# A change to a kernel

A Trainium2 kernel in Tile for eight cores. Each change is traced through the code before it is run; then its result is given, and at the end why.

## The inputs

From the reference program:

~~~python
kernel_name = 'mk_xattn_ffn_d1_seqx_r4_d8befa'
~~~

The reference program's inputs, by name, type and shape, before any split over the cores:

~~~text
x: bfloat16 [8, 256, 512]
ctx_2048: bfloat16 [8, 256, 512]
L0_xattn_time_decay: bfloat16 [512]
L0_xattn_time_first: bfloat16 [512]
L0_ffn_gate_w: bfloat16 [8, 512]
L0_ffn_w1: bfloat16 [8, 512, 2048]
L0_ffn_b1: bfloat16 [8, 2048]
L0_ffn_w2: bfloat16 [8, 2048, 512]
L0_ffn_b2: bfloat16 [8, 512]
~~~

## The kernel

This version passes the check below.

~~~python
import concourse.bass as bass
import concourse.tile as tile
from concourse import mybir
from concourse.masks import make_identity
from concourse.libnrt import get_dma_mask_from_physical, logical_to_physical_core_id, PhysicalAddress
F32 = mybir.dt.float32
BF16 = mybir.dt.bfloat16
F16 = mybir.dt.float16
U32 = mybir.dt.uint32
ACT = mybir.ActivationFunctionType
ALU = mybir.AluOpType
AX = mybir.AxisListType
EPS = 1e-5
UMAX = 75.0
SHIFT = 38.0
PRE = 3
W1_CHUNKS = [[(3, 2), (5, 3), (8, 4), (12, 4)], [(3, 5), (8, 4), (12, 4)]]
TINY = 1e-12
N_ENG = 8
PIECES = [(0, 0, 512), (1, 0, 256), (1, 256, 128), (1, 384, 128)]
AREAS = [(0, 0, 512, (0,)), (1, 0, 256, (1,)), (1, 256, 256, (2, 3))]
def input_shard_spec():
    m = ("core_a", "core_b", "hbm")
    return {"x": (m, None, None), "ctx_2048": (m, None, None)}
def _engines(mask, n):
    bits = [e for e in range(16) if mask >> e & 1][:n]
    assert len(bits) == n
    return sum(1 << e for e in bits)
class Pinned:
    def __init__(self, tc, eng):
        self.tc, self.eng = tc, eng
    def __getattr__(self, name):
        f = getattr(self.eng, name)
        return lambda *a, **k: self.tc.keep_in_program_order(f(*a, **k))
def kernel(tc, ins, outs):
    nc = tc.nc
    x, ctx = ins["x"], ins["ctx_2048"]
    td, tf = ins["L0_xattn_time_decay"], ins["L0_xattn_time_first"]
    gw, w1, b1 = ins["L0_ffn_gate_w"], ins["L0_ffn_w1"], ins["L0_ffn_b1"]
    w2, b2 = ins["L0_ffn_w2"], ins["L0_ffn_b2"]
    out = outs[0]
    with tc.sbuf_pool(name="sb", bufs=1) as sb, tc.sbuf_pool(name="wk", bufs=2) as wk:
        every = sb.tile([1, 8, 8], F32, name="every")
        gat = [sb.tile([128, 8, n], BF16, name=f"gat{i}") for i, (_, _, n, _) in enumerate(AREAS)]
        with tc.collective(
            replica_groups=[list(range(8))],
            shared_outs=[every[:], *[t[:] for t in gat]],
            sems=6,
        ) as cc:
            body(tc, nc, cc, sb, wk, every, gat, x, ctx, td, tf, gw, w1, b1, w2, b2, out)
def body(tc, nc, cc, sb, wk, every, gat, x, ctx, td, tf, gw, w1, b1, w2, b2, out):
    P = 128
    xt = sb.tile([P, 2, 512], BF16, name="xt")
    vt = sb.tile([P, 2, 512], BF16, name="vt")
    tdu = sb.tile([8, P], BF16, name="tdu")
    gwt = sb.tile([8, 512], BF16, name="gwt")
    b1t = sb.tile([P, P], BF16, name="b1t")
    pre = sb.tile([P, 8, 4, PRE * P], BF16, name="pre")
    xv = x[0].rearrange("(a p) c -> p a c", p=P)
    nc.sync.dma_start(out=xt[:, 0], in_=xv[:, 0])
    nc.scalar.dma_start(out=xt[:, 1], in_=xv[:, 1])
    nc.scalar.preload_act_table_set("natural_log_exp_and_others")
    nc.sync.dma_start(out=tdu[0:4, :], in_=td.rearrange("(g p) -> g p", p=P))
    nc.scalar.dma_start(out=tdu[4:8, :], in_=tf.rearrange("(g p) -> g p", p=P))
    nc.sync.dma_start(out=vt[:], in_=ctx[0].rearrange("(a p) c -> p a c", p=P))
    nc.sync.dma_start(out=gwt[:], in_=gw[:, :])
    nc.sync.dma_start(out=b1t[:], in_=b1.rearrange("e (f p) -> (e f) p", p=P))
    for e in range(8):
        nc.sync.dma_start(
            out=pre[:, e], in_=w1[e, :, 0 : PRE * P].rearrange("(kc p) f -> p kc f", p=P)
        )
    V, S, G_, T = (Pinned(tc, e) for e in (nc.vector, nc.scalar, nc.gpsimd, nc.tensor))
    idb = sb.tile([P, P], BF16, name="idb")
    make_identity(nc, idb[:])
    idh = sb.tile([P, P], F16, name="idh")
    V.tensor_copy(idh[:], idb[:])
    eps = sb.tile([P, 1], F32, name="eps")
    V.memset(eps[:], EPS)
    ones = sb.tile([P, P], BF16, name="ones")
    V.memset(ones[:], 1.0)
    h_tok = sb.tile([P, 2, 512], F32, name="h_tok")
    hnT = sb.tile([P, 4, 256], BF16, name="hnT")
    L = sb.tile([P, 2, 8], F32, name="L")
    b1T = sb.tile([P, P], F32, name="b1T")
    sel = sb.tile([1, 8], U32, name="sel")
    with tc.psum_pool(name="ps1", bufs=1) as ps1:
        AB = sb.tile([P, 4, 2, 257], BF16, name="AB")
        G_.memset(AB[:, :, 1, 0:1], TINY)
        st = sb.tile([P, 2, 6], F32, name="st")
        mv = sb.tile([P, 2, 2], F32, name="mv")
        rstd = sb.tile([P, 2], F32, name="rstd")
        xn = sb.tile([P, 2, 512], F16, name="xn")
        for a in range(2):
            V.bn_stats(st[:, a], xt[:, a])
        for a in range(2):
            V.bn_aggr(mv[:, a], st[:, a])
        xT = ps1.tile([P, 4, 256], BF16, name="xT", tag="xT")
        vT = ps1.tile([P, 4, 256], BF16, name="vT", tag="vT")
        xS = sb.tile([P, 4, 256], BF16, name="xS")
        vS = sb.tile([P, 4, 256], BF16, name="vS")
        tdT = ps1.tile([P, 8], BF16, name="tdT", tag="hL")
        for a in range(2):
            for g in range(4):
                T.transpose(xT[:, g, a * P : (a + 1) * P], xt[:, a, g * P : (g + 1) * P], idb[:])
        T.transpose(tdT[:], tdu[:], idb[0:8, 0:8])
        def v_in(g):
            for a in range(2):
                T.transpose(vT[:, g, a * P : (a + 1) * P], vt[:, a, g * P : (g + 1) * P], idb[:])
        for g in range(4):
            v_in(g)
        S.activation(rstd[:], mv[:, :, 1], ACT.Ln, bias=eps[:])
        S.activation(rstd[:], rstd[:], ACT.Exp, scale=-0.5)
        V.tensor_copy(xS[:, 0:2], xT[:, 0:2])
        par = sb.tile([P, 4], F32, name="par")
        V.tensor_scalar(par[:], tdT[:, 4:8], -UMAX, UMAX, ALU.max, ALU.min)
        V.tensor_copy(xS[:, 2:4], xT[:, 2:4])
        eu = sb.tile([P, 4], F32, name="eu")
        S.activation(eu[:], par[:], ACT.Exp)
        D = [sb.tile([P, P], BF16, name=f"D{g}") for g in range(4)]
        dec = sb.tile([P, 4], F32, name="dec")
        S.activation(dec[:], tdT[:, 0:4], ACT.Exp)
        S.activation(dec[:], dec[:], ACT.Exp, scale=-1.0)
        nmr = sb.tile([P, 1], F32, name="nmr")
        G_.tensor_scalar(nmr[:], mv[:, 1, 0:1], rstd[:, 1:2], -1.0, ALU.mult, ALU.mult)
        for a, g in ((0, 0), (1, 0), (0, 1)):
            c = slice(g * 256, g * 256 + 256)
            V.tensor_scalar(
                xn[:, a, c], xt[:, a, c], mv[:, a, 0:1], rstd[:, a : a + 1], ALU.subtract, ALU.mult
            )
        S.activation(
            xn[:, 1, 256:512], xt[:, 1, 256:512], ACT.Identity, bias=nmr[:], scale=rstd[:, 1:2]
        )
        for g in range(4):
            G_.tensor_scalar(D[g][:], idb[:], eu[:, g : g + 1], None, ALU.mult)
        ru = sb.tile([P, 4], F32, name="ru")
        V.tensor_scalar(ru[:], par[:], 0.0, None, ALU.max)
        for i in range(2):
            S.copy(vS[:, 2 * i : 2 * i + 2], vT[:, 2 * i : 2 * i + 2])
        kT, k_pair = [], []
        yT = sb.tile([P, 4, 256], BF16, name="yT")
        gT = sb.tile([P, 4, 16], BF16, name="gT")
        st2 = sb.tile([P, 2, 2, 6], F32, name="st2")
        M = sb.tile([P, 4], F32, name="M")
        bia = sb.tile([P, 4], F32, name="bia")
        F1 = sb.tile([P, 4, 256], BF16, name="F1")
        t1 = sb.tile([P, 4, 256], BF16, name="t1")
        nS = sb.tile([P, 3, 256], BF16, name="nS")
        r = sb.tile([P, 4, 256], BF16, name="r")
        lden = sb.tile([P, 4, 256], F32, name="lden")
        def early(n, tag):
            e = ps1.tile([P, 512], F32, name="early", tag=tag)
            for _ in range(n):
                T.matmul(e[:], idb[:], xt[:, 0], start=True, stop=True)
        def k_in(g):
            if g == 2:
                k23 = ps1.tile([P, 2, 256], F16, name="k23", tag="hK0")
                kT.extend((k23[:, 0], k23[:, 1]))
                k_pair.append(k23)
            if g < 2:
                kT.append(ps1.tile([P, 256], F16, name=f"kT{g}", tag=f"kT{g}")[:])
            for a in range(2):
                T.transpose(kT[g][:, a * P : (a + 1) * P], xn[:, a, g * P : (g + 1) * P], idh[:])
        def k_max(g):
            V.reduce_max(M[:, g : g + 1], kT[g], axis=AX.X, negate=True)
        def k_bias(g, n=1):
            V.scalar_tensor_tensor(
                bia[:, g : g + n], M[:, g : g + n], SHIFT, ru[:, g : g + n], ALU.add, ALU.subtract
            )
        def k_exp(g):
            S.activation(F1[:, g], kT[g], ACT.Exp, bias=bia[:, g : g + 1])
            if g == 2:
                G_.tensor_scalar(AB[:, :, 0, 0:1], vS[:, :, 0:1], TINY, None, ALU.mult)
            if g == 3:
                G_.tensor_tensor(g32[:], gTb[:], gmS[:].to_broadcast([P, 4, 8]), ALU.subtract)
                G_.tensor_copy(gT[:, :, 0:8], g32[:])
                G_.tensor_tensor(gT[:, :, 8:16], g32[:], gT[:, :, 0:8], ALU.subtract)
            G_.tensor_tensor(t1[:, g], F1[:, g], vS[:, g], ALU.mult)
        def scan(g, i, src):
            V.tensor_tensor_scan(
                AB[:, g, i, 1:257], dec[:, g : g + 1].to_broadcast([P, 256]), src[:, g], 0.0, ALU.mult, ALU.add
            )
        def sum2(dst, g, i, src):
            T.matmul(dst[:], idb[:], AB[:, g, i, 0:256], start=True, stop=False)
            T.matmul(dst[:], D[g][:], src[:, g], start=False, stop=True)
        def den(g):
            d = ps1.tile([P, 256], F32, name=f"den{g}", tag=("xT", "hL")[g % 2])
            sum2(d, g, 1, F1)
            S.activation(lden[:, g], d[:], ACT.Ln)
        def inv(g):
            S.activation(r[:, g], lden[:, g], ACT.Exp, scale=-1.0)
        def num(g):
            n = ps1.tile([P, 256], F32, name=f"num{g}", tag=("m1", "vT")[g % 2])
            sum2(n, g, 0, t1)
            return n
        def y_pool(g, n):
            S.copy(nS[:, g], n[:])
            G_.tensor_tensor(yT[:, g], nS[:, g], r[:, g], ALU.mult)
        def logit(src, g, first=False, last=False, halves=(0, 1)):
            for a in halves:
                T.matmul(
                    ST[:, a], src[:, g, a * P : (a + 1) * P], gT[:, g],
                    start=(first and a == 0), stop=(last and a == 1),
                )
        def h_add(g, halves=(0, 1)):
            for a in halves:
                T.matmul(
                    (hK, hX)[g // 2][a][:, g % 2 * P : (g % 2 + 1) * P],
                    yT[:, g, a * P : (a + 1) * P], idb[:], start=False, stop=(g % 2 == 1),
                )
        def x_part(i, tag):
            h = [ps1.tile([P, 256], F32, name=f"h{i}{a}", tag=f"{tag}{a}") for a in range(2)]
            for a in range(2):
                T.matmul(h[a][:], idb[:], xt[:, a, i * 256 : (i + 1) * 256], start=True, stop=False)
            return h
        def early(n, tag):
            e = ps1.tile([P, 512], F32, name="early", tag=tag)
            for _ in range(n):
                T.matmul(e[:], idb[:], xt[:, 0], start=True, stop=True)
        k_in(0)
        k_in(1)
        gP = ps1.tile([P, 4, 8], BF16, name="gP", tag="m1")
        for g in range(4):
            T.transpose(gP[:, g], gwt[:, g * P : (g + 1) * P], idb[0:8, 0:8])
        k_in(2)
        k_in(3)
        early(1, "xT")
        gTb = sb.tile([P, 4, 8], BF16, name="gTb")
        S.copy(gTb[:], gP[:])
        k_max(0)
        k_bias(0)
        k_max(1)
        V.reduce_max(M[:, 2:4], k_pair[0][:], axis=AX.X, negate=True)
        k_bias(1)
        k_exp(0)
        k_exp(1)
        gm = ps1.tile([P, 8], F32, name="gm", tag="m1")
        for g in range(4):
            T.matmul(gm[:], ones[:], gTb[:, g], start=(g == 0), stop=(g == 3))
        b1P = ps1.tile([P, P], BF16, name="b1P", tag="hL")
        T.transpose(b1P[:], b1t[:], idb[:])
        early(1, "xT")
        early(1, "xT")
        scan(0, 1, F1)
        k_bias(2, 2)
        gmS = sb.tile([P, 1, 8], F32, name="gmS")
        g32 = sb.tile([P, 4, 8], F32, name="g32")
        S.mul(gmS[:, 0], gm[:], 1.0 / 512)
        S.copy(b1T[:], b1P[:])
        k_exp(2)
        den(0)
        early(1, "hL")
        scan(0, 0, t1)
        inv(0)
        k_exp(3)
        n0 = num(0)
        y_pool(0, n0)
        scan(1, 1, F1)
        den(1)
        inv(1)
        hK = x_part(0, "hK")
        scan(1, 0, t1)
        n1 = num(1)
        y_pool(1, n1)
        hX = x_part(1, "kT")
        scan(2, 1, F1)
        den(2)
        inv(2)
        scan(3, 1, F1)
        den(3)
        inv(3)
        scan(2, 0, t1)
        n2 = num(2)
        ST = ps1.tile([P, 2, 16], F32, name="ST", tag="xT")
        for g in range(4):
            logit(xS, g, first=(g == 0))
        h_add(0)
        scan(3, 0, t1)
        h_add(1)
        n3 = num(3)
        V.tensor_tensor(yT[:, 2], n2[:], r[:, 2], ALU.mult)
        V.bn_stats(st2[:, 0, 0], hK[0][:])
        logit(yT, 0)
        logit(yT, 1)
        h_add(2)
        for a in range(2):
            c = slice(a * P, (a + 1) * P)
            V.tensor_tensor(yT[:, 3, c], n3[:, c], r[:, 3, c], ALU.mult)
            h_add(3, (a,))
        V.bn_stats(st2[:, 1, 0], hK[1][:])
        S.copy(h_tok[:, 0, 0:256], hK[0][:])
        logit(yT, 2)
        logit(yT, 3, last=True)
        for a in range(2):
            V.bn_stats(st2[:, a, 1], hX[a][:])
        warm = ps1.tile([P, PRE * P], F32, name="warm", tag="hL")
        def spin(e):
            T.matmul(warm[:], idb[:], pre[:, e, 0, :], start=True, stop=True)
        mv2 = sb.tile([P, 2, 2], F32, name="mv2")
        rs2 = sb.tile([P, 2], F32, name="rs2")
        stS = sb.tile([P, 2, 16], F32, name="stS")
        S.copy(stS[:], ST[:])
        S.copy(h_tok[:, 0, 256:512], hX[0][:])
        Lr = sb.tile([P, 2, 8], F32, name="Lr")
        G_.tensor_tensor(Lr[:], stS[:, :, 0:8], stS[:, :, 8:16], ALU.add)
        for a in range(2):
            V.bn_aggr(mv2[:, a], st2[:, a])
        S.activation(rs2[:], mv2[:, :, 1], ACT.Ln, bias=eps[:])
        S.activation(rs2[:], rs2[:], ACT.Exp, scale=-0.5)
        ls = ps1.tile([1, 8], F32, name="ls", tag="m1")
        for a in range(2):
            T.matmul(ls[:], rs2[:, a : a + 1], Lr[:, a], start=(a == 0), stop=(a == 1))
        for a in range(2):
            G_.tensor_scalar(L[:, a], Lr[:, a], rs2[:, a : a + 1], None, ALU.mult)
        hn = sb.tile([P, 2, 512], BF16, name="hn")
        def hn_part(c):
            V.tensor_scalar(
                hn[:, 0, c * 256 : (c + 1) * 256], h_tok[:, 0, c * 256 : (c + 1) * 256], mv2[:, 0, 0:1], rs2[:, 0:1],
                ALU.subtract, ALU.mult,
            )
        nmr2 = sb.tile([P, 1], F32, name="nmr2")
        V.scalar_tensor_tensor(nmr2[:], mv2[:, 1, 0:1], -1.0, rs2[:, 1:2], ALU.mult, ALU.mult)
        mine = sb.tile([1, 8], F32, name="mine")
        V.tensor_copy(mine[:], ls[:])
        for c in range(2):
            hn_part(c)
            S.activation(
                hn[:, 1, c * 256 : (c + 1) * 256], (hK, hX)[c][1][:], ACT.Identity, bias=nmr2[:], scale=rs2[:, 1:2]
            )
        inc = cc.remote_dma_broadcast_einops(
            every[:], mine[:], remote_sem=cc.sems[0], repeat="R p f -> S p R f", local_sem=cc.sems[5]
        )
        cc.wait_inc(
            cc.sems[5], nc.gpsimd.remote_dma_broadcast_local_sem_inc,
            acquire_for_writing=[mine[:]], block_collective=True,
        )
        cc.wait_inc(cc.sems[0], inc, acquire=[every[:]])
        hnP = [ps1.tile([P, 2, 256], BF16, name=f"hnP{i}", tag=t) for i, t in enumerate(("vT", "m1"))]
        for e in range(2):
            spin(e)
        for i in range(2):
            for a in range(2):
                for g in range(2):
                    c = (2 * i + g) * P
                    T.transpose(hnP[i][:, g, a * P : (a + 1) * P], hn[:, a, c : c + P], idb[:])
        S.copy(hnT[:, 0:2], hnP[0][:])
        for c in range(2):
            S.copy(h_tok[:, 1, c * 256 : (c + 1) * 256], (hK, hX)[c][1][:])
        S.preload_act_table_set("gelu_apprx_tanh_and_others")
        spin(2)
        tot = sb.tile([1, 8], F32, name="tot")
        V.reduce_sum(tot[:], every[:].rearrange("p s e -> p e s"), axis=AX.X)
        top = sb.tile([1, 8], F32, name="top")
        V.max(top[:], tot[:])
        V.max_index(sel[:], top[:], tot[:])
        V.tensor_copy(hnT[:, 2:4], hnP[1][:])
        w1s = [
            [sb.tile([P, 4, n * P], BF16, name=f"w1s{k}{c}") for c, (_, n) in enumerate(W1_CHUNKS[k])]
            for k in range(2)
        ]
        w2s = [sb.tile([P, 16, 512], BF16, name=f"w2s{k}") for k in range(2)]
        es, ep, ev = [], [], []
        def load_w1(k, c):
            f0, n = W1_CHUNKS[k][c]
            nc.sync.dma_start(
                out=w1s[k][c][:],
                in_=w1[bass.ds(es[k], 1), :, f0 * P : (f0 + n) * P].rearrange(
                    "o (kc p) f -> p (o kc) f", p=P
                ),
            )
        def load_w2(k, c):
            nc.sync.dma_start(
                out=w2s[k][:, c * 4 : (c + 1) * 4],
                in_=w2[bass.ds(es[k], 1), c * 512 : (c + 1) * 512, :].rearrange(
                    "o (f p) d -> p (o f) d", p=P
                ),
            )
        def experts(engine):
            _, v = nc.values_load_multi_w_load_instructions(
                sel[0:1, 0:2], engines=[engine], min_val=0, max_val=7,
                skip_runtime_bounds_check_because="max_index over 8 values is below 8",
            )
            return v
        es.extend(experts(mybir.EngineType.SP))
        for k in range(2):
            for c in range(len(W1_CHUNKS[k])):
                load_w1(k, c)
        b2s = sb.tile([P, 2, 512], BF16, name="b2s")
        for c in range(4):
            load_w2(0, c)
        for k in range(2):
            nc.sync.dma_start(out=b2s[:, k], in_=b2[bass.ds(es[k], 1), :].to_broadcast([P, 512]))
        for c in range(4):
            load_w2(1, c)
        ev.extend(experts(mybir.EngineType.DVE))
        b1sel = sb.tile([P, 2, 16], F32, name="b1sel")
        for k in range(2):
            nc.vector.tensor_copy(b1sel[:, k], b1T[:, bass.ds(ev[k] * 16, 16)])
        dl = sb.tile([P, 2, 1], F32, name="dl")
        nc.vector.tensor_copy(dl[:], L[:, :, bass.ds(ev[0], 1)])
        nc.vector.tensor_tensor(dl[:], dl[:], L[:, :, bass.ds(ev[1], 1)], ALU.subtract)
        rw = sb.tile([P, 2, 2], F32, name="rw")
        G = [sb.tile([P, 16, 256], BF16, name=f"G{k}") for k in range(2)]
        acc = sb.tile([P, 2, 512], F32, name="acc")
        y0 = [ps1.tile([P, 512], F32, name=f"y0{a}", tag=f"hK{a}") for a in range(2)]
        y1 = []
        blocks = []
        def mm1(k, ft):
            ps = ps1.tile([P, 256], F32, name="hps", tag=("xT", "hL", "m1", "vT")[len(blocks) % 4])
            blocks.append((k, ft))
            for kc in range(4):
                if ft < PRE:
                    w = pre[:, bass.ds(ep[k], 1), kc, ft * P : (ft + 1) * P].rearrange("p o f -> p (o f)")
                else:
                    c = max(i for i, (f0, _) in enumerate(W1_CHUNKS[k]) if f0 <= ft)
                    f = ft - W1_CHUNKS[k][c][0]
                    w = w1s[k][c][:, kc, f * P : (f + 1) * P]
                T.matmul(ps[:], w, hnT[:, kc], start=(kc == 0), stop=(kc == 3))
            nc.scalar.activation(
                G[k][:, ft], ps[:], ACT.Gelu_apprx_tanh, bias=b1sel[:, k, ft : ft + 1]
            )
        def mm2(dst, k, a, c0, n):
            for ft in range(16):
                T.matmul(
                    dst, G[k][:, ft, a * P : (a + 1) * P], w2s[k][:, ft, c0 : c0 + n],
                    start=(ft == 0), stop=(ft == 15),
                )
        def first(a, c0, n):
            mm2(y0[a][:, c0 : c0 + n], 0, a, c0, n)
            nc.vector.scalar_tensor_tensor(
                acc[:, a, c0 : c0 + n], y0[a][:, c0 : c0 + n], rw[:, 0, a : a + 1],
                h_tok[:, a, c0 : c0 + n], ALU.mult, ALU.add,
            )
        ov = out.rearrange("r (a p) c -> a p r c", a=2)
        o_area = [sb.tile([P, n], BF16, name=f"o{j}") for j, (_, _, n, _) in enumerate(AREAS)]
        def second(i):
            a, c0, n = PIECES[i]
            j = next(j for j, q in enumerate(AREAS) if i in q[3])
            a0, d0 = AREAS[j][1:3]
            y1.append(ps1.tile([P, n], F32, name=f"y1{i}", tag=("hL", "kT1", "m1", "xT")[i]))
            mm2(y1[i][:], 1, a, c0, n)
            o = o_area[j][:, c0 - a0 : c0 - a0 + n]
            nc.vector.scalar_tensor_tensor(
                o, y1[i][:], rw[:, 1, a : a + 1], acc[:, a, c0 : c0 + n], ALU.mult, ALU.add
            )
            for arm in tc.SwitchCoreId([mybir.EngineType.Pool, mybir.EngineType.SP, mybir.EngineType.Activation]):
                rank = arm.logical % 8
                if rank == 0:
                    if i != AREAS[j][3][-1]:
                        continue
                    for q in AREAS[j][3]:
                        cc.wait_inc(cc.sems[1 + q], 7 * N_ENG, acquire=[gat[j][:]])
                    nc.scalar.dma_start(out=ov[a, :, 0, a0 : a0 + d0], in_=o_area[j][:])
                    nc.sync.dma_start(out=ov[a, :, 1:8, a0 : a0 + d0], in_=gat[j][:, 1:8])
                else:
                    me = int(arm) % 128
                    to = logical_to_physical_core_id(arm.logical - rank, arm.node_id_4, trn_type="TRN2")
                    pa = PhysicalAddress.from_phys(to, node_id=arm.node_id_4)
                    cc.remote_dma(
                        gat[j][:, rank, c0 - a0 : c0 - a0 + n],
                        o,
                        remote_sem=cc.sems[1 + i],
                        pid=pa.pnc,
                        routing_id=pa.rid,
                        dma_engine_mask=_engines(get_dma_mask_from_physical(me, to), N_ENG),
                    )
        ep.extend(experts(mybir.EngineType.PE))
        for k in range(2):
            for ft in range(PRE):
                mm1(k, ft)
        for k in range(2):
            for ft in range(PRE, 16):
                mm1(k, ft)
        nc.scalar.activation(rw[:, 0, :], dl[:, :, 0], ACT.Tanh, scale=0.5)
        nc.scalar.activation(rw[:, 1, :], dl[:, :, 0], ACT.Tanh, scale=-0.5)
        nc.vector.tensor_scalar(rw[:], rw[:], 0.5, 0.5, ALU.mult, ALU.add)
        for a in range(2):
            for k in range(2):
                nc.vector.scalar_tensor_tensor(
                    h_tok[:, a], b2s[:, k],
                    rw[:, k, a : a + 1], h_tok[:, a], ALU.mult, ALU.add,
                )
        first(0, 0, 512)
        first(1, 0, 256)
        second(0)
        second(1)
        first(1, 256, 256)
        for i in range(2, 4):
            second(i)
~~~

## The check

Each version is built for the chip and then run in the instruction-level simulator with its race detector on. The run must end, and the outputs must be finite and agree with the reference within bounds. A version can fail by a data race, a semaphore race, a deadlock, NaN or inf, wrong values, a read of memory that it has not written, or a refusal by the build. The simulator fills memory that was never written with NaN and refuses most reads of bytes that still belong to an earlier tile. Tile gives a tile its slot at its first write; tiles of one tag take their slots in the order in which the code first writes them, while other ready work may be reordered; a deadlock over slots is found when the kernel is built. The race detector takes semaphore waits and drains, with what follows from them, as order. Queue order serves between TensorE's matmuls and transposes, except in the row-tile case below; on another engine it does not order a compute instruction's write after an earlier compute instruction's read, whatever the distance. It also counts as data races, when nothing orders them, two engines on one PSUM bank and 32-partition quadrant, reads included; two matmuls from different row tiles of one tiling mode into one bank and quadrant; and two Pool instructions in which different Q7 cores both read or both write the same 16 partitions, the cores being counted from each operand's start partition. A wait on an engine's compute instruction covers its earlier compute instructions. Most reads of SBUF or PSUM bytes last written under another tensor's name are refused, padding included.

## Change 1, to the kernel above

~~~diff
--- before.py
+++ after.py
@@ -90,12 +90,8 @@
         mv = sb.tile([P, 2, 2], F32, name="mv")
         rstd = sb.tile([P, 2], F32, name="rstd")
         xn = sb.tile([P, 2, 512], F16, name="xn")
-        for a in range(2):
-            V.bn_stats(st[:, a], xt[:, a])
-        for a in range(2):
-            V.bn_aggr(mv[:, a], st[:, a])
         xT = ps1.tile([P, 4, 256], BF16, name="xT", tag="xT")
-        vT = ps1.tile([P, 4, 256], BF16, name="vT", tag="vT")
+        vT = [ps1.tile([P, 2, 256], BF16, name=f"vT{i}", tag=t) for i, t in enumerate(("vT", "hK1"))]
         xS = sb.tile([P, 4, 256], BF16, name="xS")
         vS = sb.tile([P, 4, 256], BF16, name="vS")
         tdT = ps1.tile([P, 8], BF16, name="tdT", tag="hL")
@@ -103,40 +99,58 @@
             for g in range(4):
                 T.transpose(xT[:, g, a * P : (a + 1) * P], xt[:, a, g * P : (g + 1) * P], idb[:])
         T.transpose(tdT[:], tdu[:], idb[0:8, 0:8])
-        def v_in(g):
-            for a in range(2):
-                T.transpose(vT[:, g, a * P : (a + 1) * P], vt[:, a, g * P : (g + 1) * P], idb[:])
-        for g in range(4):
-            v_in(g)
-        S.activation(rstd[:], mv[:, :, 1], ACT.Ln, bias=eps[:])
-        S.activation(rstd[:], rstd[:], ACT.Exp, scale=-0.5)
-        V.tensor_copy(xS[:, 0:2], xT[:, 0:2])
-        par = sb.tile([P, 4], F32, name="par")
-        V.tensor_scalar(par[:], tdT[:, 4:8], -UMAX, UMAX, ALU.max, ALU.min)
-        V.tensor_copy(xS[:, 2:4], xT[:, 2:4])
-        eu = sb.tile([P, 4], F32, name="eu")
-        S.activation(eu[:], par[:], ACT.Exp)
-        D = [sb.tile([P, P], BF16, name=f"D{g}") for g in range(4)]
-        dec = sb.tile([P, 4], F32, name="dec")
-        S.activation(dec[:], tdT[:, 0:4], ACT.Exp)
-        S.activation(dec[:], dec[:], ACT.Exp, scale=-1.0)
-        nmr = sb.tile([P, 1], F32, name="nmr")
-        G_.tensor_scalar(nmr[:], mv[:, 1, 0:1], rstd[:, 1:2], -1.0, ALU.mult, ALU.mult)
-        for a, g in ((0, 0), (1, 0), (0, 1)):
+        def v_in(i):
+            for g in range(2):
+                for a in range(2):
+                    c = (2 * i + g) * P
+                    T.transpose(vT[i][:, g, a * P : (a + 1) * P], vt[:, a, c : c + P], idb[:])
+        def norm(a, g):
             c = slice(g * 256, g * 256 + 256)
             V.tensor_scalar(
                 xn[:, a, c], xt[:, a, c], mv[:, a, 0:1], rstd[:, a : a + 1], ALU.subtract, ALU.mult
             )
+        kT = [ps1.tile([P, 256], F16, name=f"kT{g}", tag=f"kT{g}")[:] for g in range(2)]
+        k23 = ps1.tile([P, 2, 256], F16, name="k23", tag="hK0")
+        kT.extend((k23[:, 0], k23[:, 1]))
+        def k_in(g, a):
+            T.transpose(kT[g][:, a * P : (a + 1) * P], xn[:, a, g * P : (g + 1) * P], idh[:])
+        par = sb.tile([P, 4], F32, name="par")
+        eu = sb.tile([P, 4], F32, name="eu")
+        dec = sb.tile([P, 4], F32, name="dec")
+        for a in range(2):
+            V.bn_stats(st[:, a], xt[:, a])
+            if a == 1:
+                V.tensor_scalar(par[:], tdT[:, 4:8], -UMAX, UMAX, ALU.max, ALU.min)
+            V.bn_aggr(mv[:, a], st[:, a])
+            S.activation(rstd[:, a : a + 1], mv[:, a, 1:2], ACT.Ln, bias=eps[:])
+            if a == 1:
+                S.activation(dec[:], tdT[:, 0:4], ACT.Exp)
+            S.activation(rstd[:, a : a + 1], rstd[:, a : a + 1], ACT.Exp, scale=-0.5)
+            if a == 0:
+                S.activation(eu[:], par[:], ACT.Exp)
+        S.activation(dec[:], dec[:], ACT.Exp, scale=-1.0)
+        v_in(0)
+        norm(0, 0)
+        k_in(0, 0)
+        k_in(1, 0)
+        norm(0, 1)
+        norm(1, 0)
+        k_in(0, 1)
+        k_in(1, 1)
+        v_in(1)
+        ru = sb.tile([P, 4], F32, name="ru")
+        V.tensor_scalar(ru[:], par[:], 0.0, None, ALU.max)
+        V.tensor_copy(xS[:, 0:2], xT[:, 0:2])
+        nmr = sb.tile([P, 1], F32, name="nmr")
+        G_.tensor_scalar(nmr[:], mv[:, 1, 0:1], rstd[:, 1:2], -1.0, ALU.mult, ALU.mult)
+        D = [sb.tile([P, P], BF16, name=f"D{g}") for g in range(4)]
+        for g in range(3):
+            G_.tensor_scalar(D[g][:], idb[:], eu[:, g : g + 1], None, ALU.mult)
+        S.copy(vS[:, 0], vT[0][:, 0])
         S.activation(
             xn[:, 1, 256:512], xt[:, 1, 256:512], ACT.Identity, bias=nmr[:], scale=rstd[:, 1:2]
         )
-        for g in range(4):
-            G_.tensor_scalar(D[g][:], idb[:], eu[:, g : g + 1], None, ALU.mult)
-        ru = sb.tile([P, 4], F32, name="ru")
-        V.tensor_scalar(ru[:], par[:], 0.0, None, ALU.max)
-        for i in range(2):
-            S.copy(vS[:, 2 * i : 2 * i + 2], vT[:, 2 * i : 2 * i + 2])
-        kT, k_pair = [], []
+        S.copy(vS[:, 1], vT[0][:, 1])
         yT = sb.tile([P, 4, 256], BF16, name="yT")
         gT = sb.tile([P, 4, 16], BF16, name="gT")
         st2 = sb.tile([P, 2, 2, 6], F32, name="st2")
@@ -151,15 +165,6 @@
             e = ps1.tile([P, 512], F32, name="early", tag=tag)
             for _ in range(n):
                 T.matmul(e[:], idb[:], xt[:, 0], start=True, stop=True)
-        def k_in(g):
-            if g == 2:
-                k23 = ps1.tile([P, 2, 256], F16, name="k23", tag="hK0")
-                kT.extend((k23[:, 0], k23[:, 1]))
-                k_pair.append(k23)
-            if g < 2:
-                kT.append(ps1.tile([P, 256], F16, name=f"kT{g}", tag=f"kT{g}")[:])
-            for a in range(2):
-                T.transpose(kT[g][:, a * P : (a + 1) * P], xn[:, a, g * P : (g + 1) * P], idh[:])
         def k_max(g):
             V.reduce_max(M[:, g : g + 1], kT[g], axis=AX.X, negate=True)
         def k_bias(g, n=1):
@@ -169,11 +174,8 @@
         def k_exp(g):
             S.activation(F1[:, g], kT[g], ACT.Exp, bias=bia[:, g : g + 1])
             if g == 2:
+                G_.tensor_scalar(D[3][:], idb[:], eu[:, 3:4], None, ALU.mult)
                 G_.tensor_scalar(AB[:, :, 0, 0:1], vS[:, :, 0:1], TINY, None, ALU.mult)
-            if g == 3:
-                G_.tensor_tensor(g32[:], gTb[:], gmS[:].to_broadcast([P, 4, 8]), ALU.subtract)
-                G_.tensor_copy(gT[:, :, 0:8], g32[:])
-                G_.tensor_tensor(gT[:, :, 8:16], g32[:], gT[:, :, 0:8], ALU.subtract)
             G_.tensor_tensor(t1[:, g], F1[:, g], vS[:, g], ALU.mult)
         def scan(g, i, src):
             V.tensor_tensor_scan(
@@ -183,7 +185,7 @@
             T.matmul(dst[:], idb[:], AB[:, g, i, 0:256], start=True, stop=False)
             T.matmul(dst[:], D[g][:], src[:, g], start=False, stop=True)
         def den(g):
-            d = ps1.tile([P, 256], F32, name=f"den{g}", tag=("xT", "hL")[g % 2])
+            d = ps1.tile([P, 256], F32, name=f"den{g}", tag=("hK1", "hL")[g % 2])
             sum2(d, g, 1, F1)
             S.activation(lden[:, g], d[:], ACT.Ln)
         def inv(g):
@@ -216,30 +218,29 @@
             e = ps1.tile([P, 512], F32, name="early", tag=tag)
             for _ in range(n):
                 T.matmul(e[:], idb[:], xt[:, 0], start=True, stop=True)
-        k_in(0)
-        k_in(1)
         gP = ps1.tile([P, 4, 8], BF16, name="gP", tag="m1")
         for g in range(4):
             T.transpose(gP[:, g], gwt[:, g * P : (g + 1) * P], idb[0:8, 0:8])
-        k_in(2)
-        k_in(3)
-        early(1, "xT")
+        for a in range(2):
+            for g in (2, 3):
+                k_in(g, a)
+        early(1, "hL")
         gTb = sb.tile([P, 4, 8], BF16, name="gTb")
-        S.copy(gTb[:], gP[:])
         k_max(0)
         k_bias(0)
         k_max(1)
-        V.reduce_max(M[:, 2:4], k_pair[0][:], axis=AX.X, negate=True)
+        V.reduce_max(M[:, 2:4], k23[:], axis=AX.X, negate=True)
         k_bias(1)
         k_exp(0)
+        S.copy(gTb[:], gP[:])
         k_exp(1)
+        S.copy(vS[:, 2:4], vT[1][:])
         gm = ps1.tile([P, 8], F32, name="gm", tag="m1")
         for g in range(4):
             T.matmul(gm[:], ones[:], gTb[:, g], start=(g == 0), stop=(g == 3))
         b1P = ps1.tile([P, P], BF16, name="b1P", tag="hL")
         T.transpose(b1P[:], b1t[:], idb[:])
-        early(1, "xT")
-        early(1, "xT")
+        early(2, "hK1")
         scan(0, 1, F1)
         k_bias(2, 2)
         gmS = sb.tile([P, 1, 8], F32, name="gmS")
@@ -247,40 +248,43 @@
         S.mul(gmS[:, 0], gm[:], 1.0 / 512)
         S.copy(b1T[:], b1P[:])
         k_exp(2)
+        k_exp(3)
         den(0)
         early(1, "hL")
         scan(0, 0, t1)
         inv(0)
-        k_exp(3)
         n0 = num(0)
         y_pool(0, n0)
+        G_.tensor_tensor(g32[:], gTb[:], gmS[:].to_broadcast([P, 4, 8]), ALU.subtract)
+        G_.tensor_copy(gT[:, :, 0:8], g32[:])
+        G_.tensor_tensor(gT[:, :, 8:16], g32[:], gT[:, :, 0:8], ALU.subtract)
         scan(1, 1, F1)
         den(1)
         inv(1)
-        hK = x_part(0, "hK")
         scan(1, 0, t1)
         n1 = num(1)
         y_pool(1, n1)
-        hX = x_part(1, "kT")
         scan(2, 1, F1)
         den(2)
         inv(2)
         scan(3, 1, F1)
         den(3)
+        hK = x_part(0, "hK")
+        hX = x_part(1, "kT")
         inv(3)
         scan(2, 0, t1)
         n2 = num(2)
-        ST = ps1.tile([P, 2, 16], F32, name="ST", tag="xT")
-        for g in range(4):
-            logit(xS, g, first=(g == 0))
+        S.copy(xS[:, 2:4], xT[:, 2:4])
         h_add(0)
         scan(3, 0, t1)
         h_add(1)
         n3 = num(3)
         V.tensor_tensor(yT[:, 2], n2[:], r[:, 2], ALU.mult)
         V.bn_stats(st2[:, 0, 0], hK[0][:])
-        logit(yT, 0)
-        logit(yT, 1)
+        ST = ps1.tile([P, 2, 16], F32, name="ST", tag="hL")
+        for g in range(2):
+            logit(xS, g, first=(g == 0))
+            logit(yT, g)
         h_add(2)
         for a in range(2):
             c = slice(a * P, (a + 1) * P)
@@ -288,11 +292,12 @@
             h_add(3, (a,))
         V.bn_stats(st2[:, 1, 0], hK[1][:])
         S.copy(h_tok[:, 0, 0:256], hK[0][:])
-        logit(yT, 2)
-        logit(yT, 3, last=True)
+        for g in range(2, 4):
+            logit(xS, g)
+            logit(yT, g, last=(g == 3))
         for a in range(2):
             V.bn_stats(st2[:, a, 1], hX[a][:])
-        warm = ps1.tile([P, PRE * P], F32, name="warm", tag="hL")
+        warm = ps1.tile([P, PRE * P], F32, name="warm", tag="xT")
         def spin(e):
             T.matmul(warm[:], idb[:], pre[:, e, 0, :], start=True, stop=True)
         mv2 = sb.tile([P, 2, 2], F32, name="mv2")
@@ -335,8 +340,8 @@
         )
         cc.wait_inc(cc.sems[0], inc, acquire=[every[:]])
         hnP = [ps1.tile([P, 2, 256], BF16, name=f"hnP{i}", tag=t) for i, t in enumerate(("vT", "m1"))]
-        for e in range(2):
-            spin(e)
+        for e in range(8):
+            T.matmul(warm[:, 0:96], idb[:], pre[:, e, 0, 0:96], start=True, stop=True)
         for i in range(2):
             for a in range(2):
                 for g in range(2):
~~~

### Trace

1. The diff, hunk by hunk.
 - Hunk 1: removes the early `bn_stats`/`bn_aggr` block. `vT` becomes a list of two PSUM tiles, on tags `vT` and `hK1`.
 - Hunk 2: `v_in(i)`, `norm(a, g)` and `k_in(g, a)` are redefined. `kT` and `k23` (tags `kT0`, `kT1`, `hK0`) are declared early. `par`, `eu`, `dec` and `rstd` are produced inside one loop over `a`. The copies of `vS` are split and `D[3]` is left for later.
 - Hunks 3 and 4: the old `k_in` goes. `D[3]` moves into `k_exp(2)`, and the `gT` work leaves `k_exp(3)`.
 - Hunk 5: `den` uses tags `hK1` and `hL`.
 - Hunk 6: `early` moves to tags `hL` and `hK1`; `S.copy(gTb...)` and `vS[:, 2:4]` move.
 - Hunk 7: `k_exp(3)` comes before `den(0)`, the `gT` work follows `y_pool(0, n0)`, `x_part` follows `den(3)`, `xS[:, 2:4]` is copied late, and `ST` takes tag `hL`.
 - Hunk 8: logits are interleaved, and `warm` takes tag `xT`.
 - Hunk 9: eight matmuls of 96 columns replace two spins.

2. Hunk 1, `vT`. `v_in(0)` writes `vT[0][:, 0..1]` from `vt[:, a, 0:256]`, and `v_in(1)` writes `vT[1]` from columns 256 to 511. Each tile is 2*256 bf16, 1 KiB, within a bank. `vS[:, 0]`, `vS[:, 1]` and `vS[:, 2:4]` read them afterwards in the code. All four groups of `vS` are written before their reads: t1 group 0 after `vS[:, 0]`, group 1 after `vS[:, 1]`, and group 2 after `S.copy(vS[:, 2:4], vT[1][:])`. That closes.

3. Hunk 2, the loop, run by hand in emission order.
 Trip a=0: `V.bn_stats(st[:, 0], xt[:, 0])`; the `if a == 1` for `par` is skipped; `V.bn_aggr(mv[:, 0], ...)`; Ln of `mv[:, 0, 1:2]` into `rstd[:, 0:1]`; the `if a == 1` for `dec` is skipped; Exp into `rstd[:, 0:1]`; then, `a == 0` being true, `S.activation(eu[:], par[:], ACT.Exp)`.
 Trip a=1: `bn_stats` of half 1; `V.tensor_scalar(par[:], tdT[:, 4:8], -UMAX, UMAX, ...)`; `bn_aggr`; Ln; Exp of `tdT[:, 0:4]` into `dec`; Exp into `rstd[:, 1:2]`.

4. Question: who writes `par` before `eu` reads it? The tile is made by `par = sb.tile([P, 4], F32, name="par")` just above the loop. Its only write in the whole text is `V.tensor_scalar(par[:], ...)`, under `if a == 1`. The read `S.activation(eu[:], par[:], ACT.Exp)` is under `if a == 0`, so it is emitted one trip earlier.
 Could the scheduler restore the order? Dependencies are taken from the order in which the code traces accesses. A read traced first and a write traced later give a write-after-read edge, so the DVE write is made to wait for the ACT read. The order is fixed the wrong way round. The pinning of `S` and `V` cannot reverse it either.
 Could another write under this name fill the bytes? No other line writes `par`; `ru` only reads it. The pool has `bufs=1` and the tile has its own name, so no earlier `par` exists. The suspicion stands: `eu` reads 16 bytes per partition that nothing has written.

5. Consequence. A tile gets its slot at its first write, and this read precedes that write. If the read does reach the simulator, the memory is NaN fill or another tile's bytes, never the clamped `time_first`. Exp would carry it into `eu`, into `D[g]`, and through `T.matmul(dst[:], D[g][:], src[:, g], ...)` into every denominator. The read of unwritten memory precedes any NaN that follows from it. It does not depend on the schedule.

6. The other operands of that loop. `dec` reads `tdT[:, 0:4]`, transposed before the loop by `T.transpose(tdT[:], tdu[:], idb[0:8, 0:8])`. `rstd` halves are each written by Ln before their Exp. `norm(1, 0)` follows both `mv[:, 1]` and `rstd[:, 1:2]`. `nmr` follows too. These close.
 `tdT` is read by DVE (`par`) and by ACT (`dec`) in one bank. The two are tracked accesses of one tensor by two engines, which Tile serializes per bank, so no collision follows.

7. `kT`. `k_in(0, 0)` and `k_in(1, 0)` need `xn[:, 0, 0:256]` from `norm(0, 0)`. `k_in(*, 1)` needs `norm(1, 0)`. Groups 2 and 3 need `norm(0, 1)` and the ACT Identity into `xn[:, 1, 256:512]`, both emitted before `for g in (2, 3): k_in(g, a)`. All four 128-column blocks of `k23` are written before `V.reduce_max(M[:, 2:4], k23[:], ...)`. Closed.

8. Tags. First writes on `hK1`: `vT[1]`, `early(2)`, `den0`, `den2`, `hK[1]`. `vT[1]` is last read by the `vS[:, 2:4]` copy, whose inputs come earlier on the PE queue. `den2` is read by its Ln before `x_part(0, "hK")`.
 On `hL`: `tdT`, `early`, `b1P`, `early`, `den1`, `den3`, `ST`, then later tiles. `tdT` is last read by `dec`, before `early(1, "hL")` in code. `b1P` is copied before the next `early`.
 On `xT`: the tile `xT` lives until `S.copy(xS[:, 2:4], xT[:, 2:4])`, and `warm` follows it. On `hK0`: `k23` is released after `k_exp(3)`, before `x_part`. No cycle shows.

9. `gT` and the logits. `gmS` and `gTb` are written before the three Pool lines now after `y_pool(0, n0)`. The first `logit` reads `gT` later. `D[3]` is written in `k_exp(2)`, before `den(3)`. `xS[:, 0:2]` comes from DVE early and `xS[:, 2:4]` before `logit(xS, 2)`.
 In `ST` only the first matmul (g=0, a=0) has `start`. As the Trainium skill's PSUM page says, it clears the bits of the whole bank over the quadrants it writes; the a=1 columns therefore overwrite first, then accumulate. `last` falls on `logit(yT, 3)`. Sixteen matmuls, the same terms as before.

10. The eight warm matmuls write `warm[:, 0:96]` from `pre[:, e, 0, 0:96]`, for `e` 0 to 7, all loaded. `warm` is never read. `spin(2)` still fits its 384 columns. Closed.

11. Weighing. One fault remains and it is certain: `eu` is computed in trip 0 from `par`, whose sole write is in trip 1. Nothing in the later hunks is met earlier or fails. The failure should be reported as a read of memory never written; a NaN report from the same read is the nearest alternative, and a refusal of the read at build time is another way for it to appear.

Verdict before the run: it reads memory that it has not written, or goes out of bounds (chance of passing: 3 in 100).

### Result

The version read memory that it had not written, or went out of bounds.

~~~text
concourse.bass_interp.WorkerFailure: Worker process crashed during simulation: 1 (exit code 1), 2 (exit code 1), 3 (exit code 1), 4 (exit code 1), 5 (exit code 1), 6 (exit code 1), 7 (exit code 1), 8 (exit code 1)
Worker 1 raised RuntimeError: Attempt to read data for sbuf tensor par_172 (id: 32) accessed memory that's uninitialized
(The other workers' errors are in this exception's `raised`, and on stderr.)
~~~

## Trying a fix

Step 4 found this fault. The message's `par_172`, id 32, raised on worker 1, is the tile `par` that trip 0 reads for `eu` and only trip 1 writes. The read has to move into trip 1, behind `V.tensor_scalar(par[:], ...)`; writing `par` earlier would disturb the new order on DVE.

~~~diff
--- before.py
+++ after.py
@@ -127,5 +127,5 @@
                 S.activation(dec[:], tdT[:, 0:4], ACT.Exp)
             S.activation(rstd[:, a : a + 1], rstd[:, a : a + 1], ACT.Exp, scale=-0.5)
-            if a == 0:
+            if a == 1:
                 S.activation(eu[:], par[:], ACT.Exp)
         S.activation(dec[:], dec[:], ACT.Exp, scale=-1.0)
~~~

In trip 1 the clamp now comes before the Exp into `eu`, so the read waits for a real write, and every `D[g]` is built later. ScalarE already waits there for `bn_aggr`, which follows the clamp on VectorE, so no cycle arises. Tags and PSUM accesses keep their order. The remaining risk is a fault in the later hunks that the early stop hid, such as a race over a reused bank. Chance of passing: 90 in 100.

The patched version passed the check.

The run confirms that `eu` may be read from `par` in trip 1 and that nothing hidden behind the first fault fails the check; the patched version was not run on a chip. The patch cures the fault. It gives up only the early place of `eu` in trip 0, between the two halves. Writing `par` in trip 0 before that read would be another place to mend. No later hunk was tested alone.

## Why change 1 failed

The deciding rule comes from the check: most reads of memory that the version has not written fail, and the read of `par` by `S.activation` is one of them. Python unrolls the loop, so program order is trip order. Before the change, `par` was written a few lines above `eu`, and that order protected the read. By the code alone a chip would be harmed too: `eu` would be Exp of whatever bytes lay there, scaling `D[g]` in numerator and denominator sums. Not run on a chip.

The trace in hindsight. Steps 3 and 4 decided it, and they hold.

Step 5 holds but names only the denominators. `sum2` uses `D[g]` for `num` as well as `den`, so numerators are reached too.

Step 8 holds, though its `hK1` list stops before the later `y0[1]`. "No cycle shows" is supported by the patched version, whose tags are the same and which was built and passed.

To carry over. When statements are folded into an unrolled loop under `if a == ...` guards, list for each tile the trip of its first write and of every read, and check that no read of its bytes comes before their first write, whether in an earlier trip or earlier in the same trip.
